# A change to a kernel

A Trainium2 kernel in raw Bass. Each change is traced through the code before it is run; then its result is given, and at the end why.

## The inputs

From the reference program:

~~~python
kernel_name = 'mk_decoder_preln_d2_seqx_r8_b3e2d6'
~~~

The reference program's inputs, by name, type and shape:

~~~text
x: float32 [128, 64, 128]
ctx_1024: float32 [128, 64, 128]
fside_BxSxS2_0: float32 [128, 64, 64]
mask_BxSxS2_ik1: int32 [128, 64, 64]
L0_attn_wq: float32 [128, 128]
L0_attn_bq: float32 [128]
L0_attn_wk: float32 [128, 128]
L0_attn_bk: float32 [128]
L0_attn_wv: float32 [128, 128]
L0_attn_bv: float32 [128]
L0_attn_wo: float32 [128, 128]
L0_attn_bo: float32 [128]
L0_xattn_ln_m_g: float32 [128]
L0_xattn_ln_m_b: float32 [128]
L0_xattn_ln_l_g: float32 [128]
L0_xattn_ln_l_b: float32 [128]
L0_xattn_Wq: float32 [128, 1024]
L0_xattn_Wkv: float32 [128, 2048]
L0_xattn_Wout: float32 [1024, 128]
L0_ffn_router_w: float32 [128, 8]
L0_ffn_router_b: float32 [8]
L0_ffn_w1: float32 [8, 128, 256]
L0_ffn_b1: float32 [8, 256]
L0_ffn_w2: float32 [8, 256, 128]
L0_ffn_b2: float32 [8, 128]
L1_attn_Wq: float32 [128, 256]
L1_attn_Wk: float32 [128, 256]
L1_attn_Wv: float32 [128, 128]
L1_attn_Wo: float32 [128, 128]
L1_xattn_wq_k: float32 [128, 128]
L1_xattn_wq_b: float32 [128]
L1_xattn_wk_k: float32 [128, 128]
L1_xattn_wk_b: float32 [128]
L1_xattn_wv_k: float32 [128, 128]
L1_xattn_wv_b: float32 [128]
L1_xattn_wo_k: float32 [128, 128]
L1_xattn_wo_b: float32 [128]
L1_ffn_gate_w: float32 [16, 128]
L1_ffn_gate_bias: float32 [16]
L1_ffn_gate_proj: float32 [16, 176, 128]
L1_ffn_up_proj: float32 [16, 176, 128]
L1_ffn_down_proj: float32 [16, 128, 176]
L1_ffn_shared_gate_w: float32 [352, 128]
L1_ffn_shared_up_w: float32 [352, 128]
L1_ffn_shared_down_w: float32 [128, 352]
~~~

## The kernel

This version passes the check below. Parts that the changes do not touch are left out, as marked.

~~~python
import concourse.bass as bass
from concourse import mybir
from contextlib import ExitStack
FP32 = mybir.dt.float32
INT32 = mybir.dt.int32
ALU = mybir.AluOpType
ACT = mybir.ActivationFunctionType
AX = mybir.AxisListType
BATCH, SEQ, DIM = 128, 64, 128
TOKENS = BATCH * SEQ
TILES = TOKENS // 128
SUPERS = TILES // 4
# ... lines 13 to 15 left out
def after(eng, sem, count):
    if isinstance(count, int) and count <= 0:
        return
    eng.wait_ge(sem, count)
# ... lines 20 to 32 left out
    def dve(eng, before=None, before_count=0):
# ... lines 34 to 36 left out
        eng.tensor_tensor(out=mean2[:, :], in0=me, in1=mo, op=ALU.add).then_inc(steps, 1)
        eng.tensor_tensor(out=diff[:, :], in0=me, in1=mo, op=ALU.subtract).then_inc(steps, 1)
        eng.tensor_tensor(out=tmp[:, :], in0=stats[:, :, 2], in1=stats[:, :, 5], op=ALU.add).then_inc(steps, 1)
        eng.wait_ge(steps, done + 3)
        eng.tensor_tensor(out=diff[:, :], in0=diff[:, :], in1=diff[:, :], op=ALU.mult).then_inc(steps, 1)
        eng.wait_ge(steps, done + 4)
        eng.scalar_tensor_tensor(out=tmp[:, :], in0=diff[:, :], scalar=DIM / 4.0, in1=tmp[:, :],
                                 op0=ALU.mult, op1=ALU.add).then_inc(steps, 1)
# ... lines 45 to 47 left out
        eng.scalar_tensor_tensor(out=shift[:, :], in0=mean2[:, :], scalar=-0.5, in1=scale[:, :],
                                 op0=ALU.mult, op1=ALU.mult).then_inc(steps, 1)
# ... lines 50 to 57 left out
def softmax_attention(st, tag, w, exp_scale, q_scale, ctx_dram=None, mask_dram=None, group_dram=None,
                      side_dve=None):
    nc, sem = st.nc, lambda name: st.sem(f"{tag}_{name}")
# ... lines 61 to 63 left out
    STEPS = ["xT", "q"] + (["cT"] if masked else []) + ["k", "v"]
# ... lines 65 to 69 left out
    E_RING, SHARE_RING, OWN_RING = 4, 4, 4
    TURN_E = 3 if masked else 2
    VALUES, NORM, TURN_O, OUT, ADD = (TURN_E + x for x in (1, 3, 4, 4, 5))
    with ExitStack() as mem:
        def sb(name, shape, dt=FP32):
            return mem.enter_context(nc.sbuf_tensor(f"{tag}_{name}", shape, dt))
        xn = sb("xn", [128, 4, 128])
        xT = sb("xT", [128, 512])
# ... lines 78 to 81 left out
        E = sb("E", [128, E_RING, 512])
# ... lines 83 to 109 left out
    PS = st.PS
# ... lines 111 to 116 left out
    def exists(i, k):
        return not isinstance(i, int) or 0 <= 16 * i + k < UNITS
# ... lines 119 to 122 left out
    def tokens(k, b):
        at = 128 * ((k % 8) // 2) + 64 * b
# ... lines 125 to 134 left out
        src = cT if masked and name in ("k", "v") else xT
# ... lines 136 to 204 left out
    def pe(eng, start=None, start_count=0):
# ... lines 206 to 233 left out
        src = PS[:, PREP_BANK, :]
# ... lines 235 to 314 left out
    def on_dve(dve, i, k):
# ... lines 316 to 318 left out
        if masked:
            dve.wait_ge(share_ready, 2 * n + 2)
            part = share[:, (k // 2) % SHARE_RING, :]
        else:
            dve.reciprocal(inv[:, :], O[:, :, 8]).then_inc(inv_ready, 1)
            dve.wait_ge(inv_ready, n + 1)
            part = inv[:, :]
# ... lines 326 to 329 left out
        sp, par = 2 * i + k // 8, (k // 8) % 2
# ... lines 331 to 383 left out
    def own_pool(eng, i, k):
        n, par, at = 8 * i + k // 2, (k // 8) % 2, 128 * ((k % 8) // 2)
# ... lines 386 to 388 left out
        eng.tensor_tensor(out=K_own[:, (k // 2) % OWN_RING, :, :],
                          in0=K[:, par, at:at + 128].unsqueeze(1).to_broadcast([128, 4, 128]),
                          in1=st.own4[:, :].unsqueeze(2).to_broadcast([128, 4, 128]), op=ALU.mult).then_inc(own_ready, 1)
# ... lines 392 to 394 left out
        eng.tensor_tensor(out=xs, in0=xs, in1=w.ob[:, :].unsqueeze(1).to_broadcast([128, 4, 128]), op=ALU.add)\
# ... lines 396 to 402 left out
        eng.tensor_tensor(out=Ev, in0=Ev, in1=group[:, par, j, :].unsqueeze(1).to_broadcast([128, 8, 64]),
                          op=ALU.mult).then_inc(grouped, 1)
# ... lines 405 to 422 left out
    def sp(eng, start=None, start_count=0):
# ... lines 424 to 439 left out
    s.pe, s.act, s.dve, s.pool, s.sp = pe, act, dve, pool, sp
    s.done, s.done_count = stats_done, TILES
    return s
def cross_attention(st, w, ctx_dram):
    nc, sem = st.nc, lambda name: st.sem(f"cross_{name}")
# ... lines 445 to 449 left out
    with ExitStack() as mem:
        def sb(name, shape, dt=FP32):
            return mem.enter_context(nc.sbuf_tensor(f"cross_{name}", shape, dt))
# ... lines 453 to 457 left out
        E = sb("E", [128, E_RING, 512])
# ... lines 459 to 471 left out
    PS = st.PS
# ... lines 473 to 475 left out
    def exists(i, k):
        return not isinstance(i, int) or 0 <= 16 * i + k < UNITS
# ... lines 478 to 489 left out
    def prep_pe(pe, sp, par, q):
# ... lines 491 to 499 left out
        else:
            if q == 1:
                pe.wait_ge(prep_copied, NSTEP * sp + 1)
            for hh in range(2):
                bank = PS[:, bank_at, 256 * hh:256 * hh + 256].rearrange("p (t b q) -> p t b q", b=2, q=64)
# ... lines 505 to 544 left out
    def pe(eng, start=None, start_count=0):
# ... lines 546 to 569 left out
        src = PS[:, bank_of(sp, q), :]
# ... lines 571 to 619 left out
        for src, scale, shift, first in ((st.X[:, n, :], st.scale, st.shift, 0),
                                         (C[:, par, t, :], st.c_scale, st.c_shift, 1)):
# ... lines 622 to 698 left out
    def sp(eng, start=None, start_count=0):
# ... lines 700 to 710 left out
    s.pe, s.act, s.dve, s.pool, s.sp = pe, act, dve, pool, sp
    s.done, s.done_count = stats_done, TILES
    return s
def linear_attention(st, w):
    nc, sem = st.nc, lambda name: st.sem(f"linear_{name}")
    s = Engines()
    UNITS = 2 * TILES
    STEPS = ["xT", "q0", "q1", "k0", "k1", "v"]
# ... lines 719 to 724 left out
    with ExitStack() as mem:
        def sb(name, shape, dt=FP32):
            return mem.enter_context(nc.sbuf_tensor(f"linear_{name}", shape, dt))
        xn = sb("xn", [128, 4, 128])
        xT = sb("xT", [128, 512])
# ... lines 730 to 733 left out
        E = sb("E", [128, E_RING, 512])
# ... lines 735 to 745 left out
    PS = st.PS
    S_BANK, O_BANK, TURN_BANK, PREP_BANK = 0, 2, 5, 6
    OUT_BANKS = (7, 4)
    def exists(i, k):
        return not isinstance(i, int) or 0 <= 16 * i + k < UNITS
# ... lines 751 to 815 left out
    def pe(eng, start=None, start_count=0):
# ... lines 817 to 844 left out
        src = PS[:, PREP_BANK, :]
# ... lines 846 to 860 left out
    def square_act(act, i, k):
# ... lines 862 to 864 left out
        act.activation(E[:, k % E_RING, :], PS[:, S_BANK + r, :], ACT.Square,
                       bias=st.one[:, :], scale=0.25).then_inc(squared, 1)
# ... lines 867 to 978 left out
def routed_experts(st, tag, w, experts, picks, hidden, gated, scales_count, capacity=None, out_dram=None):
    nc, sem = st.nc, lambda name: st.sem(f"{tag}_{name}")
    s = Engines()
    E, K = experts, picks
    TB = 8
    BATCHES = TILES // TB
    REGION = TOKENS + 128
    SPARE = E * REGION
# ... lines 987 to 996 stand in the diff
        def sb(name, shape, dt=FP32):
            return mem.enter_context(nc.sbuf_tensor(f"{tag}_{name}", shape, dt))
        rows = sb("rows", [128, ROWS_RING, TB, K, ROW])
        XNT = sb("XNT", [128, 2, 2, 512])
        ids = sb("ids", [128, TILES, K], INT32)
# ... lines 1002 to 1011 left out
        region_of, region_i = sb("region_of", [128, E]), sb("region_i", [128, E], INT32)
        count, blocks, blocks_i = sb("count", [128, E]), sb("blocks", [128, E]), sb("blocks_i", [128, E], INT32)
        ends, ends2, skip = sb("ends", [128, E]), sb("ends2", [128, E]), sb("skip", [128, E])
        pad_f, pad_row = sb("pad_f", [128, E]), sb("pad_row", [128, E], INT32)
        nth_i, nth = sb("nth_i", [128, NB], INT32), sb("nth", [128, NB])
# ... lines 1017 to 1038 stand in the diff
    scattered = [st.software_dma_sem(f"{tag}_scattered{c}") for c in range(ROWS_RING)]
    counted, tables, padded = sem("counted"), sem("tables"), sem("padded")
# ... lines 1041 to 1048 stand in the diff
    if gated:
        shared_gate, shared_silu, shared_up = sem("shared_gate"), sem("shared_silu"), sem("shared_up")
        shared_h, shared_ready, shared_added = sem("shared_h"), sem("shared_ready"), sem("shared_added")
    else:
        bias_loaded = sem("bias_loaded")
# ... lines 1054 to 1154 left out
        def link(ins):
            done[0] += 1
            ins.then_inc(picked, 1)
            dve.wait_ge(picked, LINKS * g + done[0])
# ... lines 1159 to 1204 left out
        link(dve.tensor_tensor(out=flat(route), in0=flat(score), in1=flat(chosen), op=ALU.mult))
        link(dve.tensor_reduce(out=rowsum, in_=route[:, :, :], axis=AX.X, op=ALU.add))
# ... lines 1207 to 1211 left out
        link(dve.tensor_tensor(out=route[:, :, :], in0=route[:, :, :], in1=wide(rowsum, TB, E), op=ALU.mult))
# ... lines 1213 to 1217 left out
        link(dve.tensor_tensor(out=slot[:, :, :], in0=rank, in1=region_of[:, :].unsqueeze(1).to_broadcast([128, TB, E]),
                               op=ALU.add))
# ... lines 1220 to 1226 left out
        link(dve.tensor_reduce(out=batch_sum[:, :], in_=chosen[:, :, :].rearrange("p t e -> p e t"), axis=AX.X, op=ALU.add))
        link(dve.tensor_tensor(out=before_batch[:, :].bitcast(R), in0=before_batch[:, :], in1=batch_sum[:, :], op=ALU.add))
    def scatter_pool(pool, g):
        pool.wait_ge(placed, 2 * g + 2)
        pool.wait_ge(rows_ready, TB * g + TB)
        for j in range(TB):
            for k in range(K):
                pool.indirect_dma_start(
                    out=rows_dram[:, :], out_offset=bass.IndirectOffsetOnAxis(ap=where[:, g % ROWS_RING, j, k:k + 1], axis=0),
                    in_=rows[:, g % ROWS_RING, j, k, :], in_offset=None).then_inc(scattered[g % ROWS_RING], 16)
    def tables_dve(dve):
        done = [0]
        def link(ins):
            done[0] += 1
            ins.then_inc(tables, 1)
            dve.wait_ge(tables, done[0])
# ... lines 1243 to 1245 left out
        link(dve.tensor_tensor(out=pad_f[:, :], in0=count[:, :], in1=region_of[:, :], op=ALU.add))
# ... lines 1247 to 1251 left out
        src, dst = blocks, ends
# ... lines 1253 to 1258 left out
        for first in range(0, NB, NTH):
            part = slice(first, first + NTH)
            link(dve.tensor_tensor(out=past[:, :, :], in0=nth[0:1, part].unsqueeze(2).to_broadcast([1, NTH, E]),
                                   in1=src[0:1, :].unsqueeze(1).to_broadcast([1, NTH, E]), op=ALU.is_ge))
            link(dve.tensor_reduce(out=expert_f[:, part], in_=past[:, :, :], axis=AX.X, op=ALU.add))
            link(dve.tensor_tensor(out=past[:, :, :], in0=past[:, :, :],
                                   in1=skip[0:1, :].unsqueeze(1).to_broadcast([1, NTH, E]), op=ALU.mult))
# ... lines 1266 to 1277 stand in the diff
        for e in range(E):
            at = sp.value_load(pad_row[0:1, e:e + 1], min_val=e * REGION, max_val=e * REGION + TOKENS)
            sp.dma_start(rows_dram[bass.ds(at, 128), :], spare_row[:, e, :]).then_inc(padded, 16)
        sp.dma_start(rows_dram[SPARE:SPARE + E * 128, :].rearrange("(m p) f -> p m f", p=128), spare_row[:, :, :]).then_inc(padded, 16)
    def exists(b):
        return 0 <= b < NB
# ... lines 1284 to 1322 stand in the diff
        after(act, x_turned, b + 1)
# ... lines 1324 to 1361 stand in the diff
    def target_dve(dve, b):
        x = b % BODY
        dve.wait_ge(y_ready, b + 1)
        y_free(dve, b)
        dve.tensor_copy(target[:, x % Y_RING:x % Y_RING + 1], XS[:, x % XS_RING, DIM:ROW].bitcast(INT32))\
# ... lines 1367 to 1380 stand in the diff
        pool.wait_ge(y_copied, b + 1)
        pool.wait_ge(target_ready, b + 1)
        after(pool, block_stored[c], 16 * (2 * i + x // FLIGHT))
        pool.indirect_dma_start(
            out=y_dram[:, :], out_offset=bass.IndirectOffsetOnAxis(ap=target[:, x % Y_RING:x % Y_RING + 1], axis=0),
            in_=Y[:, x % Y_RING, :], in_offset=None).then_inc(block_stored[c], 16)
# ... lines 1387 to 1395 left out
    def weigh_act(act, n):
        c = n % YL_RING
        act.wait_ge(yl_loaded[c], 16 * (n // YL_RING + 1))
        for k in range(K):
            part = YL[:, c, DIM * k:DIM * k + DIM]
            act.activation(part, part, ACT.Copy, scale=weight[:, n, k:k + 1]).then_inc(weighed, 1)
    def combine_dve(dve, n):
        c = n % YL_RING
        dve.wait_ge(weighed, K * (n + 1))
        dve.tensor_reduce(out=Y[:, n % Y_RING, :], in_=YL[:, c, :].rearrange("p (k d) -> p d k", k=K), axis=AX.X, op=ALU.add)\
           .then_inc(x_added, 1)
        dve.wait_ge(x_added, 2 * n + 1)
        dve.tensor_tensor(out=st.X[:, n, :], in0=Y[:, n % Y_RING, :], in1=st.X[:, n, :], op=ALU.add).then_inc(x_added, 1)
# ... lines 1409 to 1416 stand in the diff
        batch_pe(eng, 0)
        for g in range(BATCHES):
# ... lines 1419 to 1421 left out
            if gated:
                shared_pe(eng, g)
        count_pe(eng)
        eng.wait_ge(tables, TABLES)
        at = {0: expert_at(eng, weights_at, 0, STRIDE)}
# ... lines 1427 to 1438 stand in the diff
        eng.wait_ge(st.ln_steps, scales_count)
        rows_act(eng, 0)
        turned_act(eng, 0)
        for g in range(BATCHES):
            score_act(eng, g)
            if g + 1 < BATCHES:
                rows_act(eng, g + 1)
# ... lines 1446 to 1454 stand in the diff
                (silu_act if gated else gelu_act)(eng, u - GU)
        for n in range(TILES):
            weigh_act(eng, n)
    def dve(eng):
        eng.wait_ge(made, MADE)
        eng.tensor_scalar(before_batch[:, :].bitcast(R), region_i[:, :], 0.0, None, ALU.mult).then_inc(prepared, 1)
# ... lines 1461 to 1463 left out
        for g in range(BATCHES):
            batch_dve(eng, g)
            if gated:
# ... lines 1467 to 1482 stand in the diff
            eng.wait_ge(stats_done, TILES)
    prepared = sem("prepared")
    spare_made = sem("spare_made")
    def pool(eng, start, start_count):
# ... lines 1487 to 1490 left out
        eng.iota(nth_i[:, :], pattern=[[1, NB]], base=0, channel_multiplier=0).then_inc(made, 1)
        eng.wait_ge(spare_made, 2)
        eng.iota(spare_row[:, :, DIM].bitcast(INT32), pattern=[[128, E]], base=TOKENS * K, channel_multiplier=1)\
           .then_inc(made, 1)
        for g in range(BATCHES):
            scatter_pool(eng, g)
        for b in range(NB):
# ... lines 1498 to 1505 stand in the diff
            eng.wait_ge(scattered[c], 16 * TB * K * len(range(c, BATCHES, ROWS_RING)))
        eng.wait_ge(tables, TABLES)
        for b in range(NB):
            load_sp(eng, b)
        for c in range(FLIGHT):
            eng.wait_ge(block_stored[c], 16 * NB // FLIGHT)
# ... lines 1512 to 1518 left out
    s.pe, s.act, s.dve, s.pool, s.sp = pe, act, dve, pool, sp
    s.done, s.done_count = stats_done, TILES
    return s
def build(nc, a, out, stages=6):
    ctx = ExitStack()
    with ctx:
        st = Engines()
        st.nc, st.count = nc, 0
        taken, free = [], []
        def new_sem(name):
            if free:
                return free.pop()
            taken.append(ctx.enter_context(nc.semaphore(name)))
            return taken[-1]
        st.sem = new_sem
        st.software_dma_sem = lambda name: ctx.enter_context(nc.semaphore(name))
        st.ln_steps, st.ln_root = st.sem("ln_steps"), st.sem("ln_root")
        sem = st.sem
        def sb(name, shape, dt=FP32):
            return ctx.enter_context(nc.sbuf_tensor(name, shape, dt))
        st.PS = PS = ctx.enter_context(nc.psum_tensor("PS", [128, 8, 512], FP32))
        st.consts, st.CONSTS = sem("consts"), 30
        consts = st.consts
        st.X = sb("X", [128, TILES, DIM])
        st.stats = sb("stats", [128, TILES, 6])
        c_stats = sb("c_stats", [128, TILES, 6])
        st.scale, st.shift = sb("scale", [128, TILES]), sb("shift", [128, TILES])
        st.c_scale, st.c_shift = sb("c_scale", [128, TILES]), sb("c_shift", [128, TILES])
        st.ln_mean2, st.ln_diff, st.ln_tmp, st.ln_std = (
            sb("ln_mean2", [128, TILES]), sb("ln_diff", [128, TILES]), sb("ln_tmp", [128, TILES]), sb("ln_std", [128, TILES]))
        st.ident, st.ones, st.before = sb("ident", [128, 128]), sb("ones", [128, 128]), sb("before", [128, 128])
        st.causal = sb("causal", [128, 64])
        st.spread = sb("spread", [128, 24])
        st.own8, st.own4, st.own16 = sb("own8", [128, 8]), sb("own4", [128, 4]), sb("own16", [128, 4])
        st.neg_ident = sb("neg_ident", [128, 128])
        st.before_r, st.ones_r = sb("before_r", [128, 128]), sb("ones_r", [128, 128])
        st.prio = sb("prio", [128, 16])
        st.eps, st.eps_sq, st.one = sb("eps", [128, 1]), sb("eps_sq", [128, 1]), sb("one", [128, 1])
# ... lines 1557 to 1563 left out
        w0, w4 = small_heads("l0"), small_heads("l1")
        w1 = Engines()
# ... lines 1566 to 1572 stand in the diff
        w5 = Engines()
        FULL, REM, SHARED = 16, 8, 3
        INNER = 176
        REST = INNER - 128
# ... lines 1577 to 1583 stand in the diff
        first_layer = ExitStack()
# ... lines 1585 to 1591 stand in the diff
            raw0 = tmp("raw0", [128, 4, 128])
            rawT = tmp("rawT", [128, 128])
# ... lines 1594 to 1599 left out
            rawg = tmp("rawg", [128, SLOTS, 128])
            rawu = tmp("rawu", [128, SLOTS, 128])
            rawd = tmp("rawd", [128, FULL, INNER])
            rawsd = tmp("rawsd", [128, 3 * 128])
        recycled, recycled_moe = sem("recycled"), sem("recycled_moe")
        FIRST = len(taken)
# ... lines 1606 to 1617 left out
        old_sems = taken[FIRST:]
# ... lines 1619 to 1634 left out
        x_loaded, zeroed, small_loaded, padded = sem("x_loaded"), sem("zeroed"), sem("small_loaded"), sem("padded")
        w1_loaded, w2_loaded, w3_loaded, w5_loaded = sem("w1_loaded"), sem("w2_loaded"), sem("w3_loaded"), sem("w5_loaded")
        W3_LOADS, PADDED_LOADS = 3 + 4 + 3 + 1, 5 + 4
        up_loaded = sem("up_loaded")
        x_stats, ident_zero = sem("x_stats"), sem("ident_zero")
        job_done, job_dve, job_act = sem("job_done"), sem("job_dve"), sem("job_act")
        arranged = sem("arranged")
# ... lines 1642 to 1647 stand in the diff
        def times(lhsT, rhs, dst, wait=()):
            jobs.append(("times", lhsT, rhs, dst, None, None, wait))
        turn(raw0[:, 0, :], w0.q[:, :], wait=[(small_loaded, 16 * 4)])
        turn(raw0[:, 1, :], w0.k[:, :])
# ... lines 1652 to 1654 left out
        for c in range(8):
            turn(rawq[:, 128 * c:128 * c + 128], qT[:, c, :], wait=[(w1_loaded, 48)] if c == 0 else ())
            turn(rawkv[:, 128 * c:128 * c + 128], kT[:, c, :])
            turn(rawkv[:, 1024 + 128 * c:1024 + 128 * c + 128], vT[:, c, :])
        CROSS_TURNED = len(jobs)
        for h in range(HEADS):
            rows = slice(64 * (h % 2), 64 * (h % 2) + 64)
# ... lines 1662 to 1682 stand in the diff
            pe.wait_ge(zeroed, ZEROS)
            for x, (kind, one, two, dst, rows, view, wait) in enumerate(jobs):
                for wt in wait:
# ... lines 1686 to 1691 left out
                bank = PS[:, x % BANKS, :]
# ... lines 1693 to 1698 left out
        def job_copy(eng, x):
            kind, one, two, dst, rows, view, _ = jobs[x]
# ... lines 1701 to 1705 left out
                src = src[rows, :]
            if view is not None:
# ... lines 1708 to 1714 stand in the diff
        def _(sp):
            x_v = a["x"].rearrange("(t b) s d -> (b s) t d", b=2)
# ... lines 1717 to 1723 left out
            sp.wait_ge(zeroed, ZEROS)
            gp, up = a["L1_ffn_gate_proj"], a["L1_ffn_up_proj"]
            def hidden(raw, src, shared, sig):
                sp.dma_start(raw[:, 0:FULL, :], src[:, 0:128, :].rearrange("e i h -> i e h")).then_inc(sig, 16)
                pairs = src[:, 128:INNER, :].rearrange("(c two) i h -> two i c h", two=2)
                sp.dma_start(raw[0:REST, FULL:FULL + REM, :], pairs[0]).then_inc(sig, 16)
                sp.dma_start(raw[64:64 + REST, FULL:FULL + REM, :], pairs[1]).then_inc(sig, 16)
                sp.dma_start(raw[:, FULL + REM:FULL + REM + 2, :],
                             shared[0:256, :].rearrange("(c p) h -> p c h", p=128)).then_inc(sig, 16)
                sp.dma_start(raw[0:SH - 256, FULL + REM + 2, :], shared[256:SH, :]).then_inc(sig, 16)
            sp.dma_start(raw_router[:, :], a["L1_ffn_gate_w"]).then_inc(w5_loaded, 16)
            hidden(rawg, gp, a["L1_ffn_shared_gate_w"], w5_loaded)
            sp.dma_start(rawd[:, :, :], a["L1_ffn_down_proj"].rearrange("e h i -> h e i")).then_inc(w5_loaded, 16)
            sp.dma_start(rawsd[:, 0:SH], a["L1_ffn_shared_down_w"]).then_inc(w5_loaded, 16)
            hidden(rawu, up, a["L1_ffn_shared_up_w"], up_loaded)
            sp.dma_start(vb_raw[:, 0, :], a["L0_attn_bv"].partition_broadcast(128)).then_inc(padded, 16)
            sp.dma_start(vb_raw[:, 1, :], a["L1_xattn_wv_b"].partition_broadcast(128)).then_inc(padded, 16)
            sp.dma_start(raw4v[:, :], a["L1_xattn_wv_k"]).then_inc(padded, 16)
            sp.dma_start(w0.ob[:, :], a["L0_attn_bo"].partition_broadcast(128)).then_inc(padded, 16)
            sp.dma_start(w4.ob[:, :], a["L1_xattn_wo_b"].partition_broadcast(128)).then_inc(padded, 16)
# ... lines 1744 to 1746 left out
            for t, lat, con in ((w1.gain, "L0_xattn_ln_l_g", "L0_xattn_ln_m_g"), (w1.bias, "L0_xattn_ln_l_b", "L0_xattn_ln_m_b")):
                for half in range(2):
                    for odd in range(2):
                        src = a[lat if half == odd else con].partition_broadcast(64)
                        sp.dma_start(t[64 * half:64 * half + 64, odd, :], src).then_inc(w2_loaded, 16)
# ... lines 1752 to 1760 stand in the diff
            wo3 = a["L1_attn_Wo"].rearrange("(p m d) o -> m p d o", m=2, d=8)
            for b in range(2):
# ... lines 1763 to 1766 left out
            sp.dma_start(w5.router_b[:, :], a["L1_ffn_gate_bias"].partition_broadcast(128)).then_inc(w3_loaded, 16)
            ctx_v = a["ctx_1024"].rearrange("(t b) s d -> b s t d", b=2)
# ... lines 1769 to 1774 stand in the diff
                    for b in range(2):
                        sp.dma_start(craw[64 * (1 - b):64 * (1 - b) + 64, par, :, :],
                                     ctx_v[b, :, bass.ds(8 * i + 4 * par, 4), :]).then_inc(c_loaded[par], 16)
# ... lines 1778 to 1783 stand in the diff
            for x in old_sems:
                sp.sem_clear(x).then_inc(recycled, 1)
# ... lines 1786 to 1796 left out
        def _(pool):
            pool.memset(st.ident[:, :], 0.0).then_inc(ident_zero, 1)
# ... lines 1799 to 1814 left out
            at = 0
            for width, heads in ((8, 16), (16, 8)):
                part = st.spread[:, at:at + heads]
                pool.wait_ge(consts, 23 + 2 * (at > 0))
                pool.affine_select(out=part, in_=st.ones[:, 0:heads], compare_op=ALU.is_ge, fill=0.0,
                                   base=0, pattern=[[-width, heads]], channel_multiplier=1).then_inc(consts, 1)
                pool.wait_ge(consts, 24 + 2 * (at > 0))
                pool.affine_select(out=part, in_=part, compare_op=ALU.is_ge, fill=0.0,
                                   base=width - 1, pattern=[[width, heads]], channel_multiplier=-1).then_inc(consts, 1)
# ... lines 1824 to 1835 left out
            for w, src, vb in ((w0, rawT, 0), (w4, raw4v, 1)):
                v = src[:, :].rearrange("c (p h d) -> c h p d", h=2, d=8)
                bv = vb_raw[:, vb, :].rearrange("c (p h d) -> c h p d", h=2, d=8)
                for h2 in range(2):
# ... lines 1840 to 1843 left out
                    rows = slice(64 * h2, 64 * h2 + 64)
                    pool.tensor_copy(w.vb[rows, :, :], bv[rows, h2]).then_inc(arranged, 1)
# ... lines 1846 to 1852 stand in the diff
                if n == 5:
# ... lines 1854 to 1860 left out
        def _(act):
            act.wait_ge(consts, st.CONSTS)
            norms[0].act(act)
            for x in range(1, len(jobs), 2):
                src, dst = job_copy(act, x)
                act.activation(dst, src, ACT.Copy).then_inc(job_act, 1)
            act.wait_ge(padded, 16 * PADDED_LOADS)
            for n, (norm, part) in enumerate(zip(norms, parts)):
# ... lines 1869 to 1872 left out
                if n == 4:
                    act.wait_ge(recycled, len(old_sems))
                    act.nop(nofuse=True)
                    act.activation(w4.qb[:, :], w4.qb[:, :], ACT.Copy, scale=8 ** -0.5).then_inc(prepared_act, 1)
# ... lines 1877 to 1880 left out
                part.act(act)
        @block.vector
        def _(dve):
# ... lines 1884 to 1889 stand in the diff
                dve.tensor_copy(t[:, :].bitcast(mybir.dt.float32r), src[:, :]).then_inc(rounded, 1)
            dve.tensor_scalar(st.neg_ident[:, :].bitcast(mybir.dt.float32r), st.ident[:, :], NEG_FACTORS[1], None, ALU.mult)\
# ... lines 1892 to 1903 left out
            for n, (norm, part) in enumerate(zip(norms, parts)):
                if n == 1:
                    ctx_norm.dve(dve, c_stats_done, TILES)
# ... lines 1907 to 1913 stand in the diff
                if n == 5:
# ... lines 1915 to 1919 left out
        def _(pe):
# ... lines 1921 to 1927 left out
            for n, part in enumerate(parts):
                if n == 0:
                    part.pe(pe)
                else:
                    if n == 3:
                        pe.wait_ge(w3_loaded, 16 * W3_LOADS)
                    if n == 4:
# ... lines 1935 to 1941 stand in the diff
                    part.pe(pe, parts[n - 1].done, parts[n - 1].done_count)
# ... lines 1943 to 1956 left out
~~~

## The check

Each version is built for the chip and then run in the instruction-level simulator with its race detector on. The run must end, and the outputs must be finite and agree with the reference within bounds. A version can fail by a data race, a semaphore race, a deadlock, NaN or inf, wrong values, a read of memory that it has not written, or a refusal by the build. The simulator fills memory that was never written with NaN and refuses most reads of bytes that still belong to an earlier tile.

## Change 1, to the kernel above

~~~diff
--- before.py
+++ after.py
@@ -987,10 +987,9 @@
     NB = TOKENS * K // 128 + E
     ROW = DIM + 1
     SHARED = 3
-    WIDTH = 2 * hidden if gated else hidden
     STRIDE = w.stride
-    XS_RING, Y_RING, YL_RING, H_RING, FLIGHT, BODY, ROWS_RING, NTH = 8, 8, 4, 4, 4, 8, 3, 34
-    GU, TURN_H, DOWN = 1, 3, 4
+    XS_RING, Y_RING, YL_RING, FLIGHT, BODY, ROWS_RING, NTH = 8, 8, 4, 4, 8, 3, 34
+    GU, DOWN = 1, 3
     rows_dram = nc.dram_tensor(f"{tag}_slots", [SPARE + E * 128, ROW], FP32).ap()
     y_dram = nc.dram_tensor(f"{tag}_results", [TOKENS * K + E * 128, DIM], FP32).ap()
     with ExitStack() as mem:
@@ -1017,22 +1016,23 @@
         past = sb("past", [1, NTH, E])
         expert_f, row_f = sb("expert_f", [1, NB]), sb("row_f", [1, NB])
         weights_at, row_at = sb("weights_at", [1, NB], INT32), sb("row_at", [1, NB], INT32)
+        hidden_at = sb("hidden_at", [1, NB], INT32)
         if not gated:
-            bias = sb("bias", [128, E, 3 * 128])
-            bias_at = sb("bias_at", [1, NB], INT32)
+            hidden_bias, out_bias = sb("hidden_bias", [128, 2 * E]), sb("out_bias", [128, E * DIM])
+            hidden_bias_at = sb("hidden_bias_at", [1, NB], INT32)
         XS = sb("XS", [128, XS_RING, ROW])
+        hidden_w = sb("hidden_w", [128, XS_RING, w.hidden_width])
         xT = sb("xT", [128, 2, 128])
         if gated:
-            G = sb("G", [128, 2, hidden])
+            G = sb("G", [128, 2, 256])
             SG, SH = sb("SG", [128, 512]), sb("SH", [128, SHARED, 512])
-        H = sb("H", [128, H_RING, hidden])
         HT = sb("HT", [128, 2, 256])
         Y = sb("Y", [128, Y_RING, DIM])
         target = sb("target", [128, Y_RING], INT32)
         YL = sb("YL", [128, YL_RING, K * DIM])
     PS = st.PS
     XT_BANK, LOGIT_BANK, RANK_BANK, GATE_BANK, UP_BANK, SUM_BANK = 0, 2, 3, 4, 5, 6
-    GU_BANK, HT_BANK, Y_BANK = 2, 4, 6
+    GU_BANK, Y_BANK = 2, 6
     made, rows_ready = sem("made"), sem("rows_ready")
     xT_ready, xT_copied, logits_ready = sem("xT_ready"), sem("xT_copied"), sem("logits_ready")
     picked, exp_done, ranked, placed = sem("picked"), sem("exp_done"), sem("ranked"), sem("placed")
@@ -1041,8 +1041,8 @@
     block_loaded = [sem(f"block_loaded{c}") for c in range(FLIGHT)]
     block_stored = [st.software_dma_sem(f"{tag}_block_stored{c}") for c in range(FLIGHT)]
     x_turned, x_copied = sem("x_turned"), sem("x_copied")
-    gu_ready, h_summed, h_ready = sem("gu_ready"), sem("h_summed"), sem("h_ready")
-    h_turned, hT_copied, y_ready, y_copied = sem("h_turned"), sem("hT_copied"), sem("y_ready"), sem("y_copied")
+    gu_ready, silu_done, h_ready = sem("gu_ready"), sem("silu_done"), sem("h_ready")
+    y_ready, y_copied = sem("y_ready"), sem("y_copied")
     target_ready = sem("target_ready")
     yl_loaded = [sem(f"yl_loaded{c}") for c in range(YL_RING)]
     x_added, weighed = sem("x_added"), sem("weighed")
@@ -1266,12 +1266,13 @@
             link(dve.tensor_reduce(out=row_f[:, part], in_=past[:, :, :], axis=AX.X, op=ALU.add))
         link(dve.tensor_scalar(expert_f[:, :], expert_f[:, :], float(E - 1), None, ALU.min))
         link(dve.tensor_scalar(weights_at[:, :], expert_f[:, :], float(STRIDE), None, ALU.mult))
+        link(dve.tensor_scalar(hidden_at[:, :], expert_f[:, :], float(DIM), None, ALU.mult))
         if not gated:
-            link(dve.tensor_scalar(bias_at[:, :], expert_f[:, :], 384.0, None, ALU.mult))
+            link(dve.tensor_scalar(hidden_bias_at[:, :], expert_f[:, :], 2.0, None, ALU.mult))
         link(dve.scalar_tensor_tensor(out=row_at[:, :], in0=nth[0:1, :], scalar=128.0, in1=row_f[:, :],
                                       op0=ALU.mult, op1=ALU.add))
     STEPS = (E - 1).bit_length()
-    PADS_AT, TABLES = 3, 7 + 2 * STEPS + 4 * (NB // NTH) + (3 if gated else 4)
+    PADS_AT, TABLES = 3, 7 + 2 * STEPS + 4 * (NB // NTH) + (4 if gated else 5)
     def pads_sp(sp):
         sp.wait_ge(made, MADE)
         sp.wait_ge(tables, PADS_AT)
@@ -1284,39 +1285,35 @@
     def load_sp(sp, b):
         i, x = divmod(b, BODY)
         c = x % FLIGHT
-        after(sp, block_loaded[c], 16 * (2 * i + x // FLIGHT))
+        after(sp, block_loaded[c], 32 * (2 * i + x // FLIGHT))
         after(sp, target_ready, b - XS_RING + 1)
         at = sp.value_load(row_at[0:1, b:b + 1], min_val=0, max_val=SPARE + (E - 1) * 128)
         sp.dma_start(XS[:, x % XS_RING, :], rows_dram[bass.ds(at, 128), :]).then_inc(block_loaded[c], 16)
+        at = sp.value_load(hidden_at[0:1, b:b + 1], min_val=0, max_val=(E - 1) * DIM)
+        sp.dma_start(hidden_w[:, x % XS_RING, :], w.hidden_dram[bass.ds(at, DIM), :]).then_inc(block_loaded[c], 16)
     def turn_x_pe(pe, b):
         i, x = divmod(b, BODY)
-        pe.wait_ge(block_loaded[x % FLIGHT], 16 * (2 * i + x // FLIGHT + 1))
+        pe.wait_ge(block_loaded[x % FLIGHT], 32 * (2 * i + x // FLIGHT + 1))
         after(pe, x_copied, b - 1)
         pe.transpose(PS[:, XT_BANK + x % 2, 0:128], XS[:, x % XS_RING, 0:DIM], st.ident[:, :]).then_inc(x_turned, 1)
     def expert_at(eng, table, b, step):
         return eng.value_load(table[0:1, b:b + 1], min_val=0, max_val=(E - 1) * step)
-    def gate_up_pe(pe, b, at):
+    FIRST, OTHERS = slice(0, 128), (slice(64, 64 + hidden - 128) if gated else slice(0, 128))
+    def gate_up_pe(pe, b):
         x = b % BODY
         after(pe, x_copied, b + 1)
-        after(pe, h_ready if gated else h_summed, b - 1)
-        pe.matmul(PS[:, GU_BANK + x % 2, 0:WIDTH], xT[:, x % 2, :], w.experts[:, bass.ds(at, WIDTH)],
-                  start=True, stop=True).then_inc(gu_ready, 1)
-    PIECES = [(0, 128), (128, hidden - 128)]
-    def turn_h_pe(pe, b):
-        i, x = divmod(b, BODY)
-        after(pe, h_ready, b + 1)
-        after(pe, hT_copied, len(PIECES) * (b - 1) if gated else b - 1)
-        for p, (first, size) in enumerate(PIECES):
-            mm = pe.transpose(PS[0:size, HT_BANK + x % 2, 128 * p:128 * p + 128],
-                              H[:, x % H_RING, first:first + size], st.ident[:, :])
-        mm.then_inc(h_turned, 1)
+        after(pe, h_ready, 2 * (b - 1))
+        for n, (first, width) in enumerate(w.hidden_parts):
+            mm = pe.matmul(PS[0:width, GU_BANK + x % 2, 128 * n:128 * n + 128],
+                           hidden_w[:, x % XS_RING, first:first + width], xT[:, x % 2, :], start=True, stop=True)
+        mm.then_inc(gu_ready, 1)
     def down_pe(pe, b, at):
         x = b % BODY
-        after(pe, hT_copied, len(PIECES) * (b + 1) if gated else b + 1)
+        after(pe, h_ready, 2 * b + 2)
         after(pe, y_copied, b - 1)
-        for p, (_, size) in enumerate(PIECES):
-            mm = pe.matmul(PS[:, Y_BANK + x % 2, 0:DIM], HT[0:size, x % 2, 128 * p:128 * p + 128],
-                           w.experts[0:size, bass.ds(at + (WIDTH + 128 * p), DIM)], start=(p == 0), stop=(p == 1))
+        for n, part in enumerate((FIRST, OTHERS)):
+            mm = pe.matmul(PS[:, Y_BANK + x % 2, 0:DIM], HT[part, x % 2, 128 * n:128 * n + 128],
+                           w.experts[part, bass.ds(at + DIM * n, DIM)], start=(n == 0), stop=(n == 1))
         mm.then_inc(y_ready, 1)
     def x_act(act, b):
         i, x = divmod(b, BODY)
@@ -1324,38 +1321,27 @@
         after(act, gu_ready, b - 1)
         act.activation(xT[:, x % 2, :], PS[:, XT_BANK + x % 2, 0:128], ACT.Copy).then_inc(x_copied, 1)
     def gelu_act(act, b):
-        i, x = divmod(b, BODY)
-        after(act, h_summed, b + 1)
-        act.activation(H[:, x % H_RING, :], H[:, x % H_RING, :], ACT.Gelu).then_inc(h_ready, 1)
-    def bias_dve(dve, b):
-        i, x = divmod(b, BODY)
-        at = expert_at(dve, bias_at, b, 384)
-        after(dve, gu_ready, b + 1)
-        after(dve, h_turned, b - H_RING + 1)
-        dve.tensor_tensor(out=H[:, x % H_RING, :], in0=PS[:, GU_BANK + x % 2, 0:WIDTH],
-                          in1=bias_rows[:, bass.ds(at, hidden)], op=ALU.add).then_inc(h_summed, 1)
+        x = b % BODY
+        at = act.value_load(hidden_bias_at[0:1, b:b + 1], min_val=0, max_val=2 * (E - 1))
+        after(act, gu_ready, b + 1)
+        after(act, y_ready, b - 1)
+        for n in range(2):
+            act.activation(HT[:, x % 2, 128 * n:128 * n + 128], PS[:, GU_BANK + x % 2, 128 * n:128 * n + 128], ACT.Gelu,
+                           bias=hidden_bias[:, bass.ds(at + n, 1)]).then_inc(h_ready, 1)
     def silu_act(act, b):
         x = b % BODY
         after(act, gu_ready, b + 1)
-        after(act, h_ready, b - 1)
-        act.activation(G[:, x % 2, :], PS[:, GU_BANK + x % 2, 0:hidden], ACT.Silu).then_inc(h_summed, 1)
+        after(act, h_ready, 2 * (b - 1))
+        act.activation(G[:, x % 2, 0:128], PS[:, GU_BANK + x % 2, 0:128], ACT.Silu).then_inc(silu_done, 1)
+        act.activation(G[OTHERS, x % 2, 128:256], PS[0:hidden - 128, GU_BANK + x % 2, 256:384], ACT.Silu)\
+           .then_inc(silu_done, 1)
     def gated_dve(dve, b):
         x = b % BODY
-        after(dve, h_summed, b + 1)
-        after(dve, gu_ready, b + 1)
-        after(dve, h_turned, b - H_RING + 1)
-        dve.tensor_tensor(out=H[:, x % H_RING, :], in0=PS[:, GU_BANK + x % 2, hidden:WIDTH], in1=G[:, x % 2, :],
-                          op=ALU.mult).then_inc(h_ready, 1)
-    def hT_dve(dve, b):
-        i, x = divmod(b, BODY)
-        after(dve, h_turned, b + 1)
         after(dve, y_ready, b - 1)
-        if gated:
-            for p, (_, size) in enumerate(PIECES):
-                dve.tensor_copy(HT[0:size, x % 2, 128 * p:128 * p + 128],
-                                PS[0:size, HT_BANK + x % 2, 128 * p:128 * p + 128]).then_inc(hT_copied, 1)
-        else:
-            dve.tensor_copy(HT[:, x % 2, :], PS[:, HT_BANK + x % 2, 0:256]).then_inc(hT_copied, 1)
+        for n, (part, up_at) in enumerate(((FIRST, 128), (OTHERS, 256))):
+            dve.wait_ge(silu_done, 2 * b + n + 1)
+            dve.tensor_tensor(out=HT[part, x % 2, 128 * n:128 * n + 128], in0=PS[part, GU_BANK + x % 2, up_at:up_at + 128],
+                              in1=G[part, x % 2, 128 * n:128 * n + 128], op=ALU.mult).then_inc(h_ready, 1)
     def y_free(eng, b):
         i, x = divmod(b, BODY)
         after(eng, block_stored[x % FLIGHT], 16 * (2 * i + x // FLIGHT - 1))
@@ -1367,14 +1353,12 @@
            .then_inc(target_ready, 1)
     def y_dve(dve, b):
         x = b % BODY
-        at = expert_at(dve, bias_at, b, 384)
-        dve.tensor_tensor(out=Y[:, x % Y_RING, :], in0=PS[:, Y_BANK + x % 2, 0:DIM],
-                          in1=bias_rows[:, bass.ds(at + hidden, DIM)], op=ALU.add).then_inc(y_copied, 1)
-    def y_act(act, b):
-        x = b % BODY
-        act.wait_ge(y_ready, b + 1)
-        y_free(act, b)
-        act.activation(Y[:, x % Y_RING, :], PS[:, Y_BANK + x % 2, 0:DIM], ACT.Copy).then_inc(y_copied, 1)
+        if gated:
+            dve.tensor_copy(Y[:, x % Y_RING, :], PS[:, Y_BANK + x % 2, 0:DIM]).then_inc(y_copied, 1)
+        else:
+            at = dve.value_load(hidden_at[0:1, b:b + 1], min_val=0, max_val=(E - 1) * DIM)
+            dve.tensor_tensor(out=Y[:, x % Y_RING, :], in0=PS[:, Y_BANK + x % 2, 0:DIM],
+                              in1=out_bias[:, bass.ds(at, DIM)], op=ALU.add).then_inc(y_copied, 1)
     def store_pool(pool, b):
         i, x = divmod(b, BODY)
         c = x % FLIGHT
@@ -1409,8 +1393,6 @@
         if out_dram is None:
             dve.wait_ge(x_added, 2 * (n + 1))
             dve.bn_stats(st.stats[:, n, :], st.X[:, n, :]).then_inc(stats_done, 1)
-    if not gated:
-        bias_rows = bias[:, :, :].rearrange("p e f -> p (e f)")
     MADE = 3
     def pe(eng, start=None, start_count=0):
         eng.wait_ge(start, start_count)
@@ -1427,12 +1409,10 @@
         for u in range(NB + DOWN):
             if exists(u):
                 turn_x_pe(eng, u)
-            if exists(u - TURN_H):
-                turn_h_pe(eng, u - TURN_H)
             if exists(u - DOWN):
                 down_pe(eng, u - DOWN, at.pop(u - DOWN))
             if exists(u - GU):
-                gate_up_pe(eng, u - GU, at[u - GU])
+                gate_up_pe(eng, u - GU)
             if u > 0 and exists(u):
                 at[u] = expert_at(eng, weights_at, u, STRIDE)
     def act(eng):
@@ -1446,9 +1426,10 @@
                 turned_act(eng, g + 1)
             if gated:
                 shared_act(eng, g)
+        if not gated:
+            eng.wait_ge(bias_loaded, 48)
+            eng.wait_ge(tables, TABLES)
         for u in range(NB + DOWN):
-            if gated and exists(u - DOWN):
-                y_act(eng, u - DOWN)
             if exists(u):
                 x_act(eng, u)
             if exists(u - GU):
@@ -1467,16 +1448,13 @@
                 shared_dve(eng, g)
         tables_dve(eng)
         if not gated:
-            eng.wait_ge(bias_loaded, 32)
+            eng.wait_ge(bias_loaded, 48)
         for u in range(NB + DOWN):
-            if exists(u - TURN_H):
-                hT_dve(eng, u - TURN_H)
             if exists(u - DOWN):
                 target_dve(eng, u - DOWN)
-                if not gated:
-                    y_dve(eng, u - DOWN)
-            if exists(u - GU):
-                (gated_dve if gated else bias_dve)(eng, u - GU)
+                y_dve(eng, u - DOWN)
+            if gated and exists(u - GU):
+                gated_dve(eng, u - GU)
         for n in range(TILES):
             combine_dve(eng, n)
         if out_dram is None:
@@ -1498,8 +1476,12 @@
             store_pool(eng, b)
     def sp(eng, start, start_count, bias_drams=()):
         eng.wait_ge(start, start_count)
-        for src, part in zip(bias_drams, (slice(0, hidden), slice(hidden, hidden + DIM))):
-            eng.dma_start(bias[:, :, part], src.partition_broadcast(128)).then_inc(bias_loaded, 16)
+        if not gated:
+            for n in range(2):
+                eng.dma_start(hidden_bias[:, :].rearrange("p (e n) -> p e n", n=2)[:, :, n],
+                              bias_drams[0][:, 128 * n:128 * n + 128].rearrange("e p -> p e")).then_inc(bias_loaded, 16)
+            eng.dma_start(out_bias[:, :].rearrange("p (e d) -> p e d", e=E), bias_drams[1].partition_broadcast(128))\
+               .then_inc(bias_loaded, 16)
         pads_sp(eng)
         eng.wait_ge(padded, 16 * (E + 1))
         for c in range(ROWS_RING):
@@ -1566,7 +1548,8 @@
         w1.gain, w1.bias = sb("cross_gain", [128, 2, 128]), sb("cross_bias", [128, 2, 128])
         w2 = Engines()
         w2.router, w2.router_b = sb("moe0_router", [128, 8]), sb("moe0_router_b", [128, 8])
-        w2.stride = 512
+        w2.stride, w2.hidden_width, w2.hidden_parts = 256, 256, ((0, 128), (128, 128))
+        w2.hidden_dram = a["L0_ffn_w1"].rearrange("e d f -> (e d) f")
         w3 = Engines()
         w3.q, w3.k = sb("lin_wq", [128, 256]), sb("lin_wk", [128, 256])
         w3.v, w3.o = sb("lin_wv", [128, 128]), sb("lin_wo", [128, 2, 128])
@@ -1577,7 +1560,10 @@
         SH = 2 * INNER
         w5.router, w5.router_b = sb("moe1_router", [128, 16]), sb("moe1_router_b", [128, 16])
         SLOTS = FULL + REM + SHARED
-        w5.stride = 2 * INNER + 2 * 128
+        UP_REST, UP_FIRST = INNER + 16, INNER + 16 + REST
+        w5.hidden_width, w5.stride = UP_FIRST + 128, 2 * 128
+        w5.hidden_dram = nc.dram_tensor("moe1_hidden_rows", [FULL * 128, w5.hidden_width], FP32).ap()
+        w5.hidden_parts = ((0, 128), (UP_FIRST, 128), (128, UP_REST + REST - 128))
         w5.experts = sb("moe1_experts", [128, FULL * w5.stride])
         by_expert5 = w5.experts[:, :].rearrange("p (e f) -> p e f", e=FULL)
         w5.shared = sb("moe1_shared", [128, 3, SHARED, 128])
@@ -1585,7 +1571,8 @@
         large = [first_layer.enter_context(nc.sbuf_tensor(name, [128, 16, 128], FP32))
                  for name in ("cross_A", "cross_B")]
         w1.A, w1.B = large
-        w2.experts = first_layer.enter_context(nc.sbuf_tensor("moe0_experts", [128, 8 * 512], FP32))
+        w2.experts = first_layer.enter_context(nc.sbuf_tensor("moe0_experts", [128, 8 * 256], FP32))
+        hidden5 = first_layer.enter_context(nc.sbuf_tensor("moe1_hidden", [128, FULL, w5.hidden_width], FP32))
         with ExitStack() as mem:
             def tmp(name, shape, dt=FP32):
                 return mem.enter_context(nc.sbuf_tensor(name, shape, dt))
@@ -1642,6 +1629,7 @@
         prepared_act = sem("prepared_act")
         final_stored = sem("final_stored")
         rounded = sem("rounded")
+        w5_stored = sem("w5_stored")
         jobs = []
         def turn(src, dst, rows=None, view=None, wait=()):
             jobs.append(("turn", src, None, dst, rows, view, wait))
@@ -1662,21 +1650,21 @@
             times(qT[rows, h // 2, :], kT[rows, h // 2, :], w1.A[:, h, :], wait=["cross"] if h == 0 else ())
             times(vT[rows, h // 2, :], rawout[rows, h // 2, :], w1.B[:, h, :])
         turn(raw_router[:, :], w5.router[:, :], wait=[(w5_loaded, 16 * 8)])
-        def hidden_turns(raw, at, which, wait):
+        def hidden_turns(raw, at, rest_at, which, wait):
             for e in range(FULL):
-                turn(raw[:, e, :], by_expert5[:, e, at:at + 128], wait=wait if e == 0 else ())
+                turn(raw[:, e, :], hidden5[:, e, at:at + 128], wait=wait if e == 0 else ())
             for c in range(REM):
-                turn(raw[:, FULL + c, :], by_expert5[:, 2 * c:2 * c + 2, at + 128:at + INNER],
+                turn(raw[:, FULL + c, :], hidden5[:, 2 * c:2 * c + 2, rest_at:rest_at + REST],
                      view=lambda v: v.rearrange("p (two x) -> p two x", two=2)[:, :, 0:REST])
             for c in range(SHARED):
                 turn(raw[:, FULL + REM + c, :], w5.shared[:, which, c, :])
-        hidden_turns(rawg, 0, 0, ())
+        hidden_turns(rawg, 0, 128, 0, ())
         for e in range(FULL):
-            turn(rawd[:, e, 0:128], by_expert5[:, e, 2 * INNER:2 * INNER + 128])
-            turn(rawd[:, e, 128:INNER], by_expert5[0:REST, e, 2 * INNER + 128:2 * INNER + 256])
+            turn(rawd[:, e, 0:128], by_expert5[:, e, 0:128])
+            turn(rawd[:, e, 64:INNER], by_expert5[64:64 + REST, e, 128:256], rows=slice(64, 64 + REST))
         for c in range(SHARED):
             turn(rawsd[:, 128 * c:128 * c + 128], w5.shared[:, 2, c, :])
-        hidden_turns(rawu, INNER, 1, [(up_loaded, 16 * 5)])
+        hidden_turns(rawu, UP_FIRST, UP_REST, 1, [(up_loaded, 16 * 5)])
         BANKS = 8
         def job_pe(pe):
             pe.wait_ge(consts, 1)
@@ -1708,7 +1696,7 @@
                 src = view(src)
             return src, dst
         zero_list = [rawg, rawu, rawsd]
-        ZEROS = len(zero_list)
+        ZEROS = len(zero_list) + 1
         ctx.enter_context(nc.allow_non_contiguous_dma(reason="bias columns of four bytes an element"))
         block = ctx.enter_context(nc.Block())
         @block.sync
@@ -1752,9 +1740,8 @@
             sp.dma_start(w2.router[:, :], a["L0_ffn_router_w"]).then_inc(w2_loaded, 16)
             sp.dma_start(w2.router_b[:, :], a["L0_ffn_router_b"].partition_broadcast(128)).then_inc(w2_loaded, 16)
             by_expert = w2.experts[:, :].rearrange("p (e f) -> p e f", e=8)
-            sp.dma_start(by_expert[:, :, 0:256], a["L0_ffn_w1"].rearrange("e d f -> d e f")).then_inc(w2_loaded, 16)
             for f in range(2):
-                sp.dma_start(by_expert[:, :, 256 + 128 * f:384 + 128 * f],
+                sp.dma_start(by_expert[:, :, 128 * f:128 * f + 128],
                              a["L0_ffn_w2"][:, 128 * f:128 * f + 128, :].rearrange("e p d -> p e d")).then_inc(w2_loaded, 16)
             for t, src in ((w3.q, "L1_attn_Wq"), (w3.k, "L1_attn_Wk"), (w3.v, "L1_attn_Wv")):
                 sp.dma_start(t[:, :], a[src]).then_inc(w3_loaded, 16)
@@ -1769,6 +1756,7 @@
             sp.wait_ge(job_dve, (len(jobs) + 1) // 2)
             sp.wait_ge(job_act, len(jobs) // 2)
             sp.wait_ge(arranged, 8)
+            sp.dma_start(w5.hidden_dram.rearrange("(e d) f -> d e f", d=128), hidden5[:, :, :]).then_inc(w5_stored, 16)
             def load_ctx(i):
                 for par in range(2):
                     after(sp, c_stats_done, 8 * i + 4 * par - 4)
@@ -1778,6 +1766,7 @@
             peeled(sp, TILES // 8, load_ctx)
             if stages > 1:
                 cross.sp(sp, att0.done, att0.done_count)
+            sp.wait_ge(w5_stored, 16)
             if stages > 2:
                 moe0.sp(sp, cross.done, cross.done_count, (a["L0_ffn_b1"], a["L0_ffn_b2"]))
             sp.wait_ge(moe0.done, moe0.done_count)
@@ -1846,7 +1835,7 @@
             pool.wait_ge(arranged, 8)
             for n, part in enumerate(parts):
                 if n == 1:
-                    pool.wait_ge(w2_loaded, 16 * 13)
+                    pool.wait_ge(w2_loaded, 16 * 12)
                 if n == 4:
                     pool.wait_ge(recycled, len(old_sems))
                     pool.nop(nofuse=True)
@@ -1884,6 +1873,7 @@
             for t in zero_list:
                 ap = t[tuple(slice(None) for _ in t.shape)]
                 dve.memset(ap, 0.0).then_inc(zeroed, 1)
+            dve.memset(hidden5[:, :, INNER:UP_REST], 0.0).then_inc(zeroed, 1)
             dve.wait_ge(zeroed, ZEROS)
             dve.wait_ge(consts, 2)
             for t, src in ((st.before_r, st.before), (st.ones_r, st.ones)):
@@ -1907,7 +1897,7 @@
                 if n > 0:
                     norm.dve(dve)
                 if n == 2:
-                    dve.wait_ge(w2_loaded, 16 * 13)
+                    dve.wait_ge(w2_loaded, 16 * 12)
                 if n == 4:
                     dve.wait_ge(recycled, len(old_sems))
                     dve.nop(nofuse=True)
@@ -1935,7 +1925,7 @@
                         pe.wait_ge(recycled, len(old_sems))
                         pe.nop(nofuse=True)
                     if n == 2:
-                        pe.wait_ge(w2_loaded, 16 * 13)
+                        pe.wait_ge(w2_loaded, 16 * 12)
                     if n == 5:
                         pe.wait_ge(recycled_moe, len(moe0_sems))
                         pe.nop(nofuse=True)
~~~

### Trace

1. Inventory, in diff order.
   - Constants: `H_RING`, `TURN_H` and `WIDTH` go; `DOWN` becomes 3.
   - Buffers: `hidden_at`, `hidden_bias`, `out_bias`, `hidden_bias_at` and `hidden_w` arrive, `G` widens, `H` and `bias` go, and banks 4 and 5 leave the block loop.
   - Semaphores: `silu_done` replaces `h_summed`, `h_turned` and `hT_copied`.
   - Tables: one more link; `TABLES` ends in 4 or 5.
   - `load_sp`: a second DMA on `block_loaded`, counted by 32.
   - PE: `gate_up_pe` writes the hidden layer already transposed; `down_pe` reads `HT` at `FIRST` and `OTHERS`.
   - ACT and DVE: `gelu_act`, `silu_act`, `gated_dve` and `y_dve` are rewritten; `y_act`, `bias_dve` and `hT_dve` go.
   - Loops, bias loads, weight layouts: `hidden5`, `w5.hidden_dram`, `w2.hidden_dram`.
   - Setup jobs, `ZEROS` 4, `w5_stored`, and `w2_loaded` waits of 16 * 12.

2. Layout for the gated layer. INNER=176 and REST=48, so `UP_REST`=192, `UP_FIRST`=240 and the width is 368. The parts are (0,128), (240,128) and (128,112). The third puts gate columns 128..175 on PSUM partitions 0..47, pad 176..191 on 48..63, and up columns 192..239 on 64..111. `OTHERS` is 64..111. The silu moves 0..47 to `G[64:112]`; the product reads PSUM, `G` and writes `HT`, all at 64. The pad is written by `dve.memset(hidden5[:, :, INNER:UP_REST], 0.0)`. Gate 0..175 and up 192..367 come from the turns. No column is left unwritten.

3. Down weights. `turn(rawd[:, e, 64:INNER], ..., rows=slice(64, 64 + REST))` gives 112 transposed rows, of which 64..111 are columns 128..175. They land on partitions 64..111, which is where `down_pe` reads both operands. How the PE job sizes its output is in left-out lines 1686 to 1698; the copy side is visible as `src = src[rows, :]`. With stride 256, the offsets at and at+128 stay inside the expert.

4. Setup order. Can `hidden5` be stored too early? SP has waited for `zeroed` at 4 and for all of `job_dve` and `job_act` before the store. `sp.wait_ge(w5_stored, 16)` precedes `moe0.sp`, so moe1's reads of the DRAM rows and any reuse of the `first_layer` bytes after moe0 come later.

5. Space. `w5.experts` falls from 38912 to 16384 bytes a partition and `moe0_experts` from 16384 to 8192, while `hidden5` adds 23552. The first layer ends 7168 smaller. In moe0, `bias` (12288) and `H` (4096) exceed the new `hidden_w` (8192) and `out_bias` (4096). In moe1 the growth is about 10.7 KB against 22.5 KB saved. Space is not a concern.

6. Counts. The table tail is min, `weights_at`, `hidden_at`, `row_at`: 4 when gated, and 5 with `hidden_bias_at`. `bias_loaded` gets three DMAs, 48. One of the w2 DMAs is gone, so 13 becomes 12. All three printed waits changed; a further one in left-out lines cannot be ruled on.

7. Loads. For b=0, `block_loaded[0]` rises to 32 and PE waits 32. For b=4, SP first waits 32, then raises to 64. Both DMAs share the semaphore, but each wait asks for the full sum, so partial counts cannot satisfy it. Slot b%8 is refilled for b=8 after `target_ready` 1, which follows `y_ready` 1, hence after `down_pe(0)` and `gate_up_pe(0)`. The last block, b=NB-1, follows the same arithmetic.

8. Ungated block loop. Trip u=1: PE does turn 1 and gate_up 0; ACT does x 1 and gelu 0. Trip u=5: PE does turn 5, down 2 (`h_ready` 6, from gelu 2 at ACT trip 3), gate_up 4 (`h_ready` 6). ACT gelu 4 waits for `y_ready` 3, which down 2 supplies before gate_up 4. On PE the last trip, u=NB+2, has only down NB-1. No cycle. ACT waits for `tables` and `bias_loaded` before its `value_load`, and the index reaches at most 15 of 16.

9. Gated loop for deadlock. Trip 5: DVE does target 2, y 2, gated 4; gated 4 needs `y_ready` 3 and `silu_done` 9 and 10. ACT silu 4 needs gu_ready 5 and `h_ready` 6 (gated 2, DVE trip 3). PE gate_up 4 needs `h_ready` 6. It moves. `G` and `HT` slots alternate with b%2 and are freed by `h_ready` and `y_ready`.

10. Several `start=True` matmuls in one GU bank: a later one clears bits, not data, and each piece is a single matmul with disjoint columns. The stored values survive for ACT and DVE to read.

11. PSUM sharing between ACT and DVE in the gated block. Are the two engines ever in one bank unordered? Take b=0, bank 2. ACT issues silu one on `PS[:, 2, 0:128]`, raising `silu_done` to 1, then silu two on `PS[0:48, 2, 256:384]`, raising it to 2. DVE at n=0 runs `dve.wait_ge(silu_done, 2 * b + n + 1)`, that is 1, and reads `PS[0:128, 2, 128:256]`. Silu two waits for nothing that DVE does, and DVE's first product does not wait for silu two. Both read bank 2 on quadrants 0 and 1.

12. Does anything else hold them apart? `after(dve, y_ready, b - 1)` is no wait at b=0, and later concerns block b-2. The previous code waited `h_summed` b+1, after the only silu of that block, so its bank had one reader at a time. For b=1 the bank is 3, with the same pair. For n=1 DVE waits 2b+2, after both silus, so only the n=0 product is exposed.

13. The Trainium skill's PSUM page says two engines on one bank and quadrant at once raise a collision, ScalarE read with VectorE read included, disjoint columns included. Silu two starts right behind silu one, while the signal that releases DVE is silu one's completion, so overlap is the ordinary case. The bytes differ and both are reads, so a byte-level detector would be silent; one that orders banks would object.

14. Remaining places. `y_dve` follows `target_dve`, which waited `y_ready` and `y_free`. `Y_BANK` slots are held by `y_copied` b-1. `gate_up_pe` overwrites a GU bank only after both products, the second of which follows both silus. `down_pe`'s two matmuls form one accumulation group, start then stop.

15. Weighing. Layout, counts, rings and order hold in the printed lines. The single opening is the unordered ACT and DVE reading of one GU bank in moe1. The forecast is a reported data race as a PSUM bank conflict, with real doubt about whether two reads are counted; if they are not, the version should pass.

Verdict before the run: it fails with a data race (chance of passing: 45 in 100).

### Result

The version was refused by the build.

~~~text
AssertionError: matmul with a register-addressed operand needs every operand at partition 0; lhsT starts at partition 64
  line 1909, in build: @block.tensor
  line 1932, in _: part.pe(pe, parts[n - 1].done, parts[n - 1].done_count)
  line 1413, in pe: down_pe(eng, u - DOWN, at.pop(u - DOWN))
  line 1315, in down_pe: mm = pe.matmul(PS[:, Y_BANK + x % 2, 0:DIM], HT[part, x % 2, 128 * n:128 * n + 128],
~~~

## Trying a fix

The assertion allows no operand of a register-addressed matmul off partition 0, and it names `lhsT` at 64. In `down_pe`, `w.experts[part, bass.ds(at + DIM * n, DIM)]` carries the register. For n=1 in the gated layer `part` is `OTHERS`, 64..111, so `HT` and the weights both start at 64. The change's `slice(64, 64 + hidden - 128)` set this off; step 3 saw matching partitions but not this limit. `gate_up_pe` uses static slices from partition 0. The repair here puts both down operands on 0..47. Exchanging the two remainders in the third hidden part does so: up lands on PSUM 0..47, gate on 64..111, and only the silu shifts partitions, as before. The down weights' remainder turn then returns to `0:REST`.

~~~diff
--- before.py
+++ after.py
@@ -1299,5 +1299,5 @@
     def expert_at(eng, table, b, step):
         return eng.value_load(table[0:1, b:b + 1], min_val=0, max_val=(E - 1) * step)
-    FIRST, OTHERS = slice(0, 128), (slice(64, 64 + hidden - 128) if gated else slice(0, 128))
+    FIRST, OTHERS = slice(0, 128), slice(0, hidden - 128)
     def gate_up_pe(pe, b):
         x = b % BODY
@@ -1334,5 +1334,5 @@
         after(act, h_ready, 2 * (b - 1))
         act.activation(G[:, x % 2, 0:128], PS[:, GU_BANK + x % 2, 0:128], ACT.Silu).then_inc(silu_done, 1)
-        act.activation(G[OTHERS, x % 2, 128:256], PS[0:hidden - 128, GU_BANK + x % 2, 256:384], ACT.Silu)\
+        act.activation(G[OTHERS, x % 2, 128:256], PS[64:64 + hidden - 128, GU_BANK + x % 2, 256:384], ACT.Silu)\
            .then_inc(silu_done, 1)
     def gated_dve(dve, b):
@@ -1659,11 +1659,11 @@
             for c in range(SHARED):
                 turn(raw[:, FULL + REM + c, :], w5.shared[:, which, c, :])
-        hidden_turns(rawg, 0, 128, 0, ())
+        hidden_turns(rawg, 0, UP_REST, 0, ())
         for e in range(FULL):
             turn(rawd[:, e, 0:128], by_expert5[:, e, 0:128])
-            turn(rawd[:, e, 64:INNER], by_expert5[64:64 + REST, e, 128:256], rows=slice(64, 64 + REST))
+            turn(rawd[:, e, 128:INNER], by_expert5[0:REST, e, 128:256])
         for c in range(SHARED):
             turn(rawsd[:, 128 * c:128 * c + 128], w5.shared[:, 2, c, :])
-        hidden_turns(rawu, UP_FIRST, UP_REST, 1, [(up_loaded, 16 * 5)])
+        hidden_turns(rawu, UP_FIRST, 128, 1, [(up_loaded, 16 * 5)])
         BANKS = 8
         def job_pe(pe):
~~~

Both down operands now start at partition 0, in the ungated layer too, where hidden is 256 and `OTHERS` remains 0..127. Hidden columns 128..175 hold up, 176..191 the zero pad and 192..239 gate, so every column is still written. Job counts, semaphore counts and space stay as they were. The silu's move from 64 to 0 should be legal. The main risk is the overlap of step 11, the second silu beside the first product in one bank, which the build had hidden. Chance of passing: 62 in 100.

The patched version failed with a data race.

~~~text
PsumBankConflict: PSUM bank conflict (core 0): DVE READ(PS) and the earlier Activation READ(PS) both use PSUM bank 2, partitions 64-95, and nothing orders them: the earlier instruction is Activation instruction #2959 and engine DVE is only synchronized with Activation instructions through #2958. Two engines may not access one 2048-byte PSUM bank within the same 32-partition quadrant at the same time, reads included and whether or not their bytes overlap (here partitions 64-111 on Activation and 0-127 on DVE): the bank is one single-ported RAM per partition and the hardware does not arbitrate. On trn2 the NEFF runs to completion and NRT reports TRAINIUM_NC_ERROR_TYPE_PSUM_COLLISION (NRT_EXEC_COMPLETED_WITH_ERR, code 1004), a colliding read can return corrupted data and a colliding Activation or DVE write is mostly dropped; measured for every pairing of a PE write, an Activation read or write and a DVE read or write in one block, clean across quadrants and across banks. Order the two with a semaphore wait, or put them on different banks. (neuron-cc's scheduler fences such pairs, in a p
~~~

### A second try, on top of the first

The first try removed the refusal, since the version now builds and runs; the fault of steps 11 to 13 then shows. Activation's read of partitions 64-111 is the second silu, `PS[64:64 + hidden - 128, ...]`; DVE's read of 0-127 is the n=0 product, on `PS[FIRST, ...]`. Bank 2 is `GU_BANK` at even b. At n=0 `dve.wait_ge(silu_done, 2 * b + n + 1)` counts only the first silu, #2958, so #2959 stays unordered, with quadrants 2 and 3 shared. The old `h_summed` wait covered the block's only silu. The repair must order both silus before either product: a count of 2b+2 does, for banks 2 and 3 alike. Moving pieces to other banks would change the layout for no need. The message is cut in its last sentence.

~~~diff
--- before.py
+++ after.py
@@ -1340,5 +1340,5 @@
         after(dve, y_ready, b - 1)
         for n, (part, up_at) in enumerate(((FIRST, 128), (OTHERS, 256))):
-            dve.wait_ge(silu_done, 2 * b + n + 1)
+            dve.wait_ge(silu_done, 2 * b + 2)
             dve.tensor_tensor(out=HT[part, x % 2, 128 * n:128 * n + 128], in0=PS[part, GU_BANK + x % 2, up_at:up_at + 128],
                               in1=G[part, x % 2, 128 * n:128 * n + 128], op=ALU.mult).then_inc(h_ready, 1)
~~~

Both silus of block b are complete before DVE touches its GU bank, and Activation returns to that bank only after `h_ready` 2(b+1), which both products supply. No wait cycle arises: the silus wait for `gu_ready` and for earlier products, never for this block's. In the printed block loop Activation otherwise reads banks 0 and 1 and DVE banks 6 and 7. What remains is a value error in the exchanged layout or a fault in left-out lines, which the conflict could have hidden. Chance of passing: 86 in 100.

The patched version passed the check.

The passing run bears out the starts at partition 0 and the wait for both silus; the patched version was not run on a chip. The last patch cures the conflict with order the shared bank requires. It gives up overlap of the n=0 product with the second silu. "for no need" is too strong: the block loop leaves banks 4 and 5 unused, and separate banks could keep that overlap. For the same reason "must order both silus before either product" is too strong: only the second silu and the n=0 product lacked an order. The printed lines show no other place to mend.

## Why change 1 failed

The builder wants every operand of a matmul with a register-addressed operand to start at partition 0; that rule comes from the message. The earlier kernel met it with `HT[0:size, ...]` and `w.experts[0:size, ...]`.

The second fault falls under the Trainium skill's PSUM page: two engines need an order on one bank and quadrant, two reads included. Before the change, one silu per block and the `h_summed` wait kept them apart.

On a chip. The build refuses this version, so no program exists and nothing reaches a chip.

The trace in hindsight. Step 3 went wrong. It says the rows "land on partitions 64..111, which is where `down_pe` reads both operands", and then checks only that the offsets stay inside the expert. That the two operands match was taken as legal. The new start was not set against the register offset `bass.ds(at + DIM * n, DIM)` in the same instruction, nor against the removed slices from partition 0.

Step 15 carries the error on: it lets "layout" hold and ranks a run-time hazard first, although a refusal while building comes before any run. It also says that the version should pass if two reads are not counted, which the refusal rules out.

Steps 11 to 13 hold. The refusal hid their fault, and the run of the first try reported it. The exchanged layout moved the second silu's read from quadrants 0 and 1 to 2 and 3, but the n=0 product reads all four. In the patched version that product waits for both silus.

To carry over. When a change moves a matmul's operand to another start partition, or gives one a register offset such as `bass.ds(at, ...)`, check the two together: if any operand has such an offset, this builder wants all of them at partition 0.
